# A change to a kernel

A Trainium2 kernel in raw Bass. Each change is traced through the code before it is run; then its result is given, and at the end why.

## The inputs

From the reference program:

~~~python
kernel_name = 'mk_lm_tower_d1_tok_ids1024_r4_cd6884'
~~~

The reference program's inputs, by name, type and shape:

~~~text
x: int32 [2, 2048]
L0_tok_emb_table: float32 [8000, 256]
L0_tok_Wq: float32 [6, 8, 32, 256]
L0_tok_Wk: float32 [6, 8, 32, 256]
L0_tok_Wv: float32 [6, 8, 32, 256]
L0_tok_Wo: float32 [6, 256, 256]
L0_tok_ff_w1: float32 [6, 1024, 256]
L0_tok_ff_b1: float32 [6, 1024]
L0_tok_ff_w2: float32 [6, 256, 1024]
L0_tok_ff_b2: float32 [6, 256]
L0_tok_ln1_w: float32 [6, 256]
L0_tok_ln1_b: float32 [6, 256]
L0_tok_ln2_w: float32 [6, 256]
L0_tok_ln2_b: float32 [6, 256]
L0_attn_w_q: float32 [256, 1024]
L0_attn_w_kv: float32 [256, 2048]
L0_attn_w_out: float32 [1024, 256]
L0_attn_b_out: float32 [256]
L0_attn_sort_w: float32 [1, 12, 128, 64]
L0_ffn_ln_g: float32 [256]
L0_ffn_ln_b: float32 [256]
L0_ffn_Wr: float32 [256, 7]
L0_ffn_W1: float32 [7, 256, 1024]
L0_ffn_W3: float32 [7, 256, 1024]
L0_ffn_W2: float32 [7, 1024, 256]
L0_ffn_W1s: float32 [256, 1024]
L0_ffn_W3s: float32 [256, 1024]
L0_ffn_W2s: float32 [1024, 256]
~~~

## The kernel

This version passes the check below. Parts that the changes do not touch are left out, as marked.

~~~python
from contextlib import ExitStack
import concourse.bass as bass
from concourse import mybir
F32 = mybir.dt.float32
F32R = mybir.dt.float32r
I32 = mybir.dt.int32
U32 = mybir.dt.uint32
ALU = mybir.AluOpType
ACT = mybir.ActivationFunctionType
AX = mybir.AxisListType
P = 128
D = 256
DC = D // P
N_TOK = 4096
G = 512
NG = N_TOK // G
GT = G // P
F = 1024
FC = F // P
# ... lines 20 to 22 left out
def held(eng, value):
    if not isinstance(value, int):
        value = eng.snap(value)
        eng.compute_val(value)
    return value
def tower(nc, ctx, io, x32, rows_for, acc):
    def sb(name, shape, dt=F32):
        return ctx.enter_context(nc.sbuf_tensor(name, shape, dt))
    def sem(name):
        return ctx.enter_context(nc.semaphore(name))
# ... lines 33 to 61 left out
    ps_tok = ctx.enter_context(nc.psum_tensor("t_ps_tok", [P, GT, D], F32))
    ps_feat = ctx.enter_context(nc.psum_tensor("t_ps_feat", [P, DC, G], F32))
    ps_h = ctx.enter_context(nc.psum_tensor("t_ps_h", [P, 2, G], F32))
    ps_y = ctx.enter_context(nc.psum_tensor("t_ps_y", [P, DC, G], F32))
# ... lines 66 to 158 left out
    def _(act):
# ... lines 160 to 187 left out
        def scale_second(k, l):
            count = held(act, k + 1)
# ... lines 190 to 197 left out
        def hidden(s, l, m):
            before = m >= 2 or not (isinstance(s, int) and s == 0)
            count = held(act, s * FC + (m + 1))
# ... lines 201 to 217 left out
        def body(s, l, b, par):
            two = not (isinstance(s, int) and s == 0)
            l_next, l_prev = ((s + 1) // NG) % LAYERS, (s - 1) // NG
            hidden(s, l, 0)
            hidden(s, l, 1)
            root(0, s + 1)
            hidden(s, l, 2)
            normalise(0, s + 1, 0, GT)
            hidden(s, l, 3)
            scale_first(s + 1, l_next, 1 - b)
            hidden(s, l, 4)
            hidden(s, l, 5)
            hidden(s, l, 6)
            if two:
                root(1, s - 1)
                normalise(1, s - 1, 0, GT)
            hidden(s, l, 7)
            if two:
                scale_second(s - 1, l_prev)
# ... lines 237 to 242 left out
    def _(pe):
        pe.wait_ge(eye_ready, 2)
        ident_ap = eye[:, 0, 0:P]
        for l in range(LAYERS):
# ... lines 247 to 249 left out
            for kc in range(DC):
                for hc in range(DC):
                    mm = pe.matmul(ps_h[:, l % 2, kc * D:(kc + 1) * D], a32[:, l % 2, 0, hc * D + kc * P:hc * D + (kc + 1) * P],
                                   a32[:, l % 2, 1, hc * D:(hc + 1) * D], start=(hc == 0), stop=(hc == DC - 1))
            mm.then_inc(mix_done, 1)
        for g in range(NG):
# ... lines 256 to 258 left out
            for t in range(GT):
                for c in range(DC):
                    tr = pe.transpose(ps_feat[:, c, t * P:(t + 1) * P], xn[g % 2][:, t, c * P:(c + 1) * P], ident_ap)
# ... lines 262 to 266 left out
        def mixing(k):
# ... lines 268 to 273 left out
            for t in range(GT):
                for kc in range(DC):
                    tok = slice(t * P, (t + 1) * P)
                    mm = passes(ps_tok[:, t, :], (x_hi[:, kc, tok], x_lo[:, kc, tok]),
                                (mix_hi[:, kc, :], mix_lo[:, kc, :]), kc == 0, kc == DC - 1)
            mm.then_inc(z_done, 1)
        def forward(n, k):
            pe.wait_ge(xn_ready[n], k + 1)
            for c in range(DC):
                for t in range(GT):
                    tr = pe.transpose(ps_feat[:, c, t * P:(t + 1) * P], xn[n][:, t, c * P:(c + 1) * P], ident_ap)
            tr.then_inc(fwd_done[n], 1)
        def back(k):
            pe.wait_ge(u2_ready, k + 1)
            pe.wait_ge(xn_ready[0], k + 3)
            for t in range(GT):
                for c in range(DC):
                    tr = pe.transpose(ps_tok[:, t, c * P:(c + 1) * P], u2[:, c, t * P:(t + 1) * P], ident_ap)
            tr.then_inc(back_done, 1)
        def up(s, b, par, m):
# ... lines 294 to 297 left out
            for kc in range(DC):
                mm = passes(ps_h[:, m % 2, :], (w1(w_hi, par, kc, m), w1(w_lo, par, kc, m)),
                            (a_hi[:, b, kc, :], a_lo[:, b, kc, :]), kc == 0, kc == DC - 1)
            mm.then_inc(ff1_done, 1)
        def down(s, par, k):
# ... lines 303 to 306 left out
            for oc in range(DC):
                mm = passes(ps_y[:, oc, :], (w2(w_hi, par, k, oc), w2(w_lo, par, k, oc)),
                            (h_hi[:, k, :], h_lo[:, k, :]), k == 0, k == FC - 1)
            if k == FC - 1:
                mm.then_inc(ff2_done, 1)
# ... lines 312 to 315 left out
        def body(s, l, b, par):
            two = not (isinstance(s, int) and s == 0)
            mixing(s + 1)
            pe.wait_ge(w_split, l * NG + NG)
            up(s, b, par, 0)
            up(s, b, par, 1)
            for m in range(2, FC):
                up(s, b, par, m)
                down(s, par, m - 2)
                if m == 3:
                    if isinstance(s, int) and s < 2:
                        pe.wait_ge(a32_ready, s + 1)
                    else:
                        pe.wait_ge(x_ready, s + (NG - 1))
                    forward(0, s + 1)
                if m == 5 and two:
                    back(s - 1)
            down(s, par, FC - 2)
            if two:
                pe.wait_ge(a32_ready, s + 2)
                forward(1, s - 1)
            down(s, par, FC - 1)
# ... lines 338 to 341 left out
        for t in range(GT):
            for c in range(DC):
                tr = pe.transpose(ps_tok[:, t, c * P:(c + 1) * P], u2[:, c, t * P:(t + 1) * P], ident_ap)
        tr.then_inc(back_done, 1)
# ... lines 346 to 348 left out
    def _(dve):
# ... lines 350 to 354 left out
        dve.tensor_tensor(idf[:, 2, :], idf[:, 0, :], idf[:, 1, :], ALU.add).then_inc(ids_steps, 1)
# ... lines 356 to 363 left out
        for l in range(LAYERS):
            dve.wait_ge(eye_ready, 2)
            dve.wait_ge(mix_done, l + 1)
            dve.tensor_tensor(mix[:, l, :], ps_h[:, l % 2, :], eye[:].rearrange("p a b -> p (a b)"), ALU.add).then_inc(mix_ready, 1)
# ... lines 368 to 382 left out
        def statistics(n, k):
# ... lines 384 to 390 left out
            count = held(dve, k + 1)
            dve.wait_ge(eye_ready, 2)
            dve.wait_ge(stats_done[n], count)
# ... lines 394 to 397 left out
            dve.tensor_scalar(var_eps[n][:], mv[n][:, :, 1], EPS, None, ALU.add).then_inc(ve_done[n], 1)
# ... lines 399 to 409 left out
        def residual(k, b, l):
# ... lines 411 to 413 left out
            for c in range(DC):
                ins = dve.scalar_tensor_tensor(out=u2[:, c, :], in0=ps_y[:, c, :], scalar=vec[:, l, FF_B2 + c:FF_B2 + c + 1],
                                               in1=a32[:, b, c, :], op0=ALU.add, op1=ALU.add)
# ... lines 417 to 426 left out
        def body(s, l, b, par):
            two = not (isinstance(s, int) and s == 0)
            if two:
                residual(s - 1, 1 - b, (s - 1) // NG)
            statistics(0, s + 1)
            low_hidden(s, 0)
            reciprocal(0, s + 1)
            low_hidden(s, 1)
            low_hidden(s, 2)
            split_x(s + 2)
            low_hidden(s, 3)
            split_a(s + 1, 1 - b)
            low_hidden(s, 4)
            low_hidden(s, 5)
            if two:
                statistics(1, s - 1)
            low_hidden(s, 6)
            if two:
                reciprocal(1, s - 1)
            piece(s, b, par)
            low_hidden(s, 7)
# ... lines 448 to 459 left out
HEADS = 16
DH = 64
PAIRS = HEADS // 2
LOCAL_PAIRS = 2
SORT_PAIRS = PAIRS - LOCAL_PAIRS
SEQ = 2048
BATCH = N_TOK // SEQ
BK = 32
NB = SEQ // BK
BT = P // BK
ST = SEQ // P
SG = SEQ // G
NEG = -3.4028234663852886e38
def attention(nc, ctx, io, x32):
    def sb(name, shape, dt=F32):
        return ctx.enter_context(nc.sbuf_tensor("a_" + name, shape, dt))
    def sem(name):
        return ctx.enter_context(nc.semaphore("a_" + name))
    y_hi = sb("y_hi", [P, DC, SEQ], F32R)
    y_lo = sb("y_lo", [P, DC, SEQ], F32R)
# ... lines 480 to 484 left out
    q_t = sb("q_t", [P, SEQ])
    keys = sb("keys", [P, 2, SEQ + 2])
    v_t = sb("v_t", [P, SEQ + 2 * BK])
    v_by_t = sb("v_by_t", [P, SEQ])
    k_bk = sb("k_bk", [P, BK // 2, P])
    v_bk = sb("v_bk", [P, BK // 2, P])
    v_tok = [sb(f"v_tok{i}", [P, ST, P]) for i in range(2)]
    scratch = sb("scratch", [P, 2, 1024])
    p_diag = sb("p_diag", [P, 2, 32, P])
    att_hi = sb("att_hi", [P, SEQ], F32R)
    att_lo = sb("att_lo", [P, SEQ], F32R)
    ident = sb("ident", [P, P])
    stats = q_t[:, 0:GT * 6].rearrange("p (t n) -> p t n", t=GT)
    mv = q_t[:, 64:64 + GT * 2].rearrange("p (t n) -> p t n", t=GT)
    var_eps, std, rstd, nmr = (q_t[:, 128 + 64 * n:128 + 64 * n + GT] for n in range(4))
    b_out = sb("b_out", [P, DC])
    sort_w = sb("sort_w", [P, 2, NB])
    sums = sb("sums", [P, 2, NB])
    r_log = sb("r_log", [P, NB])
    r_two = sb("r_two", [P, 2, NB])
# ... lines 505 to 509 left out
    mixed_t = scratch[:].rearrange("p a b -> p (a b)")
    x_static = scratch[:].rearrange("p a (c n) -> p a c n", c=DC)
    own_keys = keys[:, 0, 1:1 + SEQ]
    mixed_keys = keys[:, 1, 1:1 + SEQ]
    xn = [v_tok[i][:, 0:8, :].rearrange("p a b -> p (a b)").rearrange("p (t d) -> p t d", t=GT) for i in range(2)]
    values = {True: [v_tok[0], v_tok[1], k_bk], False: [v_tok[0], v_tok[1]]}
    ring = ctx.enter_context(nc.psum_tensor("a_ring", [P, 4, G], F32))
    quad = ctx.enter_context(nc.psum_tensor("a_quad", [P, 4, G], F32))
    ident_ready = sem("ident_ready")
# ... lines 519 to 534 left out
    sort_loaded = sem("sort_loaded")
    proj_done = sem("proj_done")
    proj_read = sem("proj_read")
    sums_done = sem("sums_done")
    turned = {True: sem("turned_local"), False: sem("turned_sort")}
    turned_read = {True: sem("turned_read_local"), False: sem("turned_read_sort")}
    logits_done = sem("logits_done")
    logits_read = sem("logits_read")
# ... lines 543 to 552 left out
    s_done = {k: sem("s_done_" + n) for k, n in kinds.items()}
    s_read = {k: sem("s_read_" + n) for k, n in kinds.items()}
# ... lines 555 to 562 left out
    v_by_t_ready = sem("v_by_t_ready")
    x_staged = sem("x_staged")
    pv_done = {k: sem("pv_done_" + n) for k, n in kinds.items()}
    att_hi_ready = sem("att_hi_ready")
    att_ready = sem("att_ready")
    out_done = sem("out_done")
# ... lines 569 to 584 stand in the diff
        sp.dma_start(b_out[:], io["b_out"]).then_inc(bias_loaded, 16)
# ... lines 586 to 592 stand in the diff
            sp.wait_ge(wo_ready, i + 1)
            sp.dma_start(w_stage[:], io["wa"][(i + 1) % PAIRS]).then_inc(w_loaded, 16)
        pairs(sp, start, body)
        sp.wait_ge(w_loaded, 16 * (BATCH * PAIRS + 1))
    @block.gpsimd
    def _(pool):
        pool.memset(ident[:], 0.0).then_inc(ident_ready, 1)
        pool.wait_ge(ident_ready, 1)
        pool.affine_select(out=ident[:], in_=ident[:], compare_op=ALU.not_equal, fill=1.0, base=0,
                           pattern=[[-1, P]], channel_multiplier=1).then_inc(ident_ready, 1)
# ... lines 603 to 605 left out
        pool.memset(keys[:, 0, 0:1], 0.0)
        pool.memset(keys[:, 0, SEQ + 1:], 0.0)
        pool.memset(v_t[:, 0:BK], 0.0)
        pool.memset(v_t[:, BK + SEQ:], 0.0).then_inc(pads_ready, 1)
        pool.wait_ge(bias_loaded, 16)
        def split_weights(i):
            count = held(pool, i * 16 + 16)
            pool.wait_ge(ident_ready, 2)
            pool.wait_ge(w_loaded, count)
# ... lines 615 to 617 left out
                               w_hi[:].rearrange("p a b c -> p (a b c)").bitcast(F32), ALU.subtract).then_inc(w_ready, 1)
        def split_out_weights(i):
            pool.tensor_copy(wo_hi[:], w_stage[:, 3, :]).then_inc(w_hi_done, 1)
            pool.wait_ge(w_hi_done, i * 2 + 2)
            pool.tensor_tensor(wo_lo[:], w_stage[:, 3, :], wo_hi[:].bitcast(F32), ALU.subtract).then_inc(wo_ready, 1)
        split_weights(0)
# ... lines 624 to 633 stand in the diff
                pool.tensor_copy(v_by_t[:].rearrange("p (t v) -> p v t", v=NB),
                                 v_t[:, BK:BK + SEQ].rearrange("p (v t) -> p v t", t=BK)).then_inc(v_by_t_ready, 1)
            count = held(pool, i * 8 + 8)
            pool.wait_ge(ident_ready, 2)
            pool.wait_ge(out_done, count)
            split_out_weights(i + 1)
        pairs(pool, start, body)
    @block.scalar
    def _(act):
        act.wait_ge(pads_ready, 1)
        def start(b):
            for g in range(SG):
# ... lines 646 to 649 left out
                if g >= 2:
                    act.wait_ge(fwd_done, k - 1)
                for t in range(GT):
                    ins = act.activation(xn[g % 2][:, t, :], ring[:, (g % 2) * 2 + t // 2, (t % 2) * D:(t % 2 + 1) * D], ACT.Identity,
                                         scale=rstd[:, t:t + 1], bias=nmr[:, t:t + 1])
                ins.then_inc(xn_ready, 1)
# ... lines 656 to 661 stand in the diff
                act.wait_ge(proj_done, i * 12 + (j + 1))
                src = ring[:, j % 4, :]
                if kind == 0:
                    ins = act.activation(q_t[:, g * G:(g + 1) * G], src, ACT.Copy)
                elif kind == 1:
                    nb = G // BK
                    ins = act.activation(own_keys.rearrange("p (t v) -> p v t", v=NB)[:, g * nb:(g + 1) * nb, :],
                                         src.rearrange("p (v t) -> p v t", t=BK), ACT.Copy)
# ... lines 670 to 697 stand in the diff
                if u >= 2:
                    act.wait_ge(p_ready[local], n * U + (u - 1))
                act.activation(scratch[:, u % 2, 0:2 * T * W].rearrange("p (r n) -> p r n", r=2),
                               quad[:, (u % 2) * 2:(u % 2) * 2 + 2, 0:T * W], ACT.Copy, scale=SCALE[local]).then_inc(s_read[local], 1)
            def exponent(u):
                act.wait_ge(s_sub_done[local], n * U + (u + 1))
                sc = scratch[:, u % 2, 0:2 * T * W]
# ... lines 705 to 719 stand in the diff
        pe.wait_ge(ident_ready, 2)
        pe.wait_ge(pads_ready, 1)
        def start(b):
            def back(g):
                pe.wait_ge(x_staged, b * SG + (g + 1))
                if g >= 2:
                    pe.wait_ge(xn_ready, b * SG + (g - 1))
                else:
                    pe.wait_ge(x_added, b * (PAIRS * 8) + 1)
                for t in range(GT):
                    for c in range(DC):
                        tr = pe.transpose(ring[:, (g % 2) * 2 + t // 2, (t % 2) * D + c * P:(t % 2) * D + (c + 1) * P],
                                          x_static[:, g % 2, c, t * P:(t + 1) * P], ident[:])
                tr.then_inc(back_done, 1)
            back(0)
            for g in range(SG):
# ... lines 736 to 740 left out
                else:
                    pe.wait_ge(att_ready, b * (PAIRS * 4) + 1)
                for c in range(DC):
                    for t in range(GT):
                        tr = pe.transpose(quad[:, (g % 2) * 2 + c, t * P:(t + 1) * P], xn[g % 2][:, t, c * P:(c + 1) * P], ident[:])
# ... lines 746 to 751 stand in the diff
        def passes(out, lhs, rhs, start, stop):
            pe.matmul(out, lhs[0], rhs[0], start=start, stop=False)
            pe.matmul(out, lhs[0], rhs[1], start=False, stop=False)
            return pe.matmul(out, lhs[1], rhs[0], start=False, stop=stop)
        def project(i, parts=(0, 1, 2)):
            if parts[0] == 0:
                pe.wait_ge(w_ready, i + 1)
            for j in [4 * part + g for part in parts for g in range(SG)]:
                kind, g = j // SG, j % SG
                if j >= 4:
                    pe.wait_ge(proj_read, i * 12 + (j - 3))
                for kc in range(DC):
# ... lines 764 to 801 stand in the diff
                for unit in range(4):
                    src = (k_bk, v_bk)[unit // 2]
                    count = held(pe, n * 4 + (unit - 1) if unit >= 2 else i * 4 + 1)
                    pe.wait_ge(ident_ready, 2)
                    if unit >= 2:
                        pe.wait_ge(mix_read, count)
                    else:
                        pe.wait_ge(att_ready, count)
                    for m in range(8):
                        for r in range(2):
                            at = (m % 4) * P
                            mm = pe.matmul(quad[r * DH:(r + 1) * DH, (unit % 2) * 2 + m // 4, at:at + P],
# ... lines 814 to 845 stand in the diff
                if local:
                    pe.wait_ge(s_read[local], n * U + min(u + 3, U))
                else:
                    pe.wait_ge(s_read[local], n * U + (u + 1))
                pe.wait_ge(ident_ready, 2)
                pe.wait_ge(p_ready[local], count)
                for t in range(T):
                    tile = u * T + t
                    for r in range(2):
                        for w in range(W):
                            mm = pe.matmul(quad[r * DH:(r + 1) * DH, tile // GT, (tile % GT) * P:(tile % GT + 1) * P],
# ... lines 857 to 876 stand in the diff
        dve.memset(s_max[:], 0.0).then_inc(r_max_done, 1)
        dve.memset(s_sum[:], 0.0).then_inc(x_added, 1)
        dve.memset(s_inv[:], 0.0).then_inc(att_ready, 1)
        dve.wait_ge(bias_loaded, 16)
        dve.wait_ge(pads_ready, 1)
        def start(b):
            def stage(g):
                if g >= 2:
                    dve.wait_ge(back_done, b * SG + (g - 1))
                dve.tensor_copy(x_static[:, g % 2], x32[:, :, bass.ds(b * SEQ + g * G, G)]).then_inc(x_staged, 1)
            stage(0)
            stage(1)
            for g in range(SG):
# ... lines 890 to 893 left out
                for t in range(GT):
                    ins = dve.bn_stats(stats[:, t, :], ring[:, (g % 2) * 2 + t // 2, (t % 2) * D:(t % 2 + 1) * D])
                ins.then_inc(norm_steps, 1)
                count = held(dve, k * 3 + 1)
                dve.wait_ge(ident_ready, 2)
                dve.wait_ge(norm_steps, count)
# ... lines 900 to 903 left out
                dve.tensor_scalar(var_eps, mv[:, :, 1], EPS, None, ALU.add).then_inc(ve_done, 1)
# ... lines 905 to 910 left out
                                         op0=ALU.mult, op1=ALU.mult).then_inc(nmr_done, 1)
                dve.wait_ge(y_hi_ready, k + 1)
                ys = slice(g * G, (g + 1) * G)
                dve.tensor_tensor(y_lo[:, :, ys], quad[:, (g % 2) * 2:(g % 2) * 2 + 2, :], y_hi[:, :, ys].bitcast(F32), ALU.subtract).then_inc(y_ready, 1)
                for c in range(DC):
# ... lines 916 to 926 stand in the diff
                dve.tensor_scalar(r_small[:, 1:2], r_small[:, 0:1], -1.0, None, ALU.mult).then_inc(r_neg_done, 1)
                dve.wait_ge(r_exp_done, n + 1)
                dve.reciprocal(r_small[:, 3:4], r_small[:, 2:3]).then_inc(r_inv_done, 1)
                dve.wait_ge(r_inv_done, n + 1)
                for c in range(2):
                    ins = dve.tensor_scalar(r_two[:, c, :], r_log[:], r_small[:, 3:4], None, ALU.mult)
                ins.then_inc(r_two_done, 1)
                dest_k = mixed_keys.rearrange("p (t u) -> p t u", u=NB)
                dest_v = mixed_t.rearrange("p (u t) -> p t u", t=BK)
                for unit in range(4):
                    dve.wait_ge(mix_done, n * 4 + (unit + 1))
                    for half in range(2):
                        at = (unit % 2) * 16 + half * 8
                        ins = dve.tensor_copy((dest_k, dest_v)[unit // 2][:, at:at + 8, :],
                                              quad[:, (unit % 2) * 2 + half, :].rearrange("p (t u) -> p t u", u=NB))
                    ins.then_inc(mix_read, 1)
            U, T, W = UNITS[local], TILES[local], BLOCKS[local] * BK
            for u in range(U):
                k = n * U + u
                sc = scratch[:, u % 2, 0:2 * T * W]
                rows3 = sc.rearrange("p (a w) -> p a w", w=W)
                dve.wait_ge(s_read[local], k + 1)
                if local and u == 0:
                    dve.memset(sc.rearrange("p (r t w) -> p r t w", r=2, t=T)[0:BK, :, 0, 0:BK], NEG).then_inc(s_masked, 1)
                    dve.wait_ge(s_masked, n * 2 + 1)
                if local and u == U - 1:
                    dve.memset(sc.rearrange("p (r t w) -> p r t w", r=2, t=T)[P - BK:P, :, T - 1, 2 * BK:3 * BK], NEG).then_inc(s_masked, 1)
                    dve.wait_ge(s_masked, n * 2 + 2)
                mx, sm, iv = (x[:, 0:2 * T] for x in (s_max, s_sum, s_inv))
                dve.tensor_reduce(mx, rows3, AX.X, ALU.max).then_inc(s_max_done[local], 1)
                dve.wait_ge(s_max_done[local], k + 1)
                dve.tensor_tensor(rows3, rows3, mx.unsqueeze(2).to_broadcast([P, 2 * T, W]), ALU.subtract).then_inc(s_sub_done[local], 1)
                dve.wait_ge(s_exp_done[local], k + 1)
                dve.tensor_reduce(sm, rows3, AX.X, ALU.add).then_inc(s_sum_done[local], 1)
# ... lines 961 to 963 left out
                dve.tensor_tensor(rows3, rows3, iv.unsqueeze(2).to_broadcast([P, 2 * T, W]), ALU.mult).then_inc(s_norm_done[local], 1)
                dve.wait_ge(s_norm_done[local], k + 1)
                if u >= 2:
                    dve.wait_ge(pv_done[local], n * U + (u - 1))
                for j in range(BT):
# ... lines 969 to 975 stand in the diff
            at = (i // PAIRS) * SEQ
            dve.wait_ge(bias_added, (i // PAIRS) * SG + SG)
            for j in range(8):
                g, oc = j // 2, j % 2
                dve.wait_ge(out_done, i * 8 + (j + 1))
                xs = x32[:, oc, bass.ds(at + g * G, G)]
                dve.tensor_tensor(xs, ring[:, j % 4, :], xs, ALU.add).then_inc(x_added, 1)
        pairs(dve, start, body)
E = 7
CAP = 732
ET = -(-CAP // P)
# ... lines 987 to 989 left out
NT = N_TOK // P
# ... lines 991 to 993 left out
def experts(nc, ctx, io, x32, rows_for, acc):
    def sb(name, shape, dt=F32):
        return ctx.enter_context(nc.sbuf_tensor("e_" + name, shape, dt))
    def sem(name):
        return ctx.enter_context(nc.semaphore("e_" + name))
# ... lines 999 to 1012 left out
    ident = sb("ident", [P, P])
# ... lines 1014 to 1033 left out
    before = sb("before", [DH, 2 * NT, ES])
# ... lines 1035 to 1042 left out
    ps = ctx.enter_context(nc.psum_tensor("e_ps", [P, 8, G], F32))
# ... lines 1044 to 1057 left out
    logits_done = sem("logits_done")
# ... lines 1059 to 1074 left out
    turned = sem("turned")
# ... lines 1076 to 1087 left out
    JS = NG
    def jobs(eng, body):
        body(0, 0, None, None)
        body(1, 1, None, (0, 0, None))
        with eng.Fori(1, JS // 2 - 1) as i:
# ... lines 1093 to 1097 left out
        with eng.Fori(1, E - 1) as e:
# ... lines 1099 to 1118 left out
    def _(sp):
# ... lines 1120 to 1142 left out
        with sp.Fori(0, E - 1) as e:
            sp.wait_ge(tok_done, e + 1)
            sp.wait_ge(gate_steps, e * 3 + 3)
            sp.wait_ge(turned, e * 3 + 3)
# ... lines 1147 to 1150 left out
    def _(pool):
        pool.memset(ident[:], 0.0).then_inc(iota_done, 1)
# ... lines 1153 to 1156 left out
        pool.affine_select(out=ident[:], in_=ident[:], compare_op=ALU.not_equal, fill=1.0, base=0,
# ... lines 1158 to 1176 left out
        per = -(-len(sends) // (JS - 2))
        for j in range(JS):
            for k, t in sends[j * per:(j + 1) * per]:
# ... lines 1180 to 1186 left out
            pool.dma_start(acc[j * G:(j + 1) * G, :].rearrange("(t p) d -> p t d", p=P), yo[:, 0:GT, :],
                           accum_op=ALU.add).then_inc(y_sent, 16)
        def body(e, more):
            if more:
                for m in range(FC):
                    low_weights(e * FC + (2 * FC + m), m)
            pool.wait_ge(y_read, e + (JS + 1))
            for t in range(ET):
                count = held(pool, e * (16 * ET) + 16 * (JS + t))
                pool.wait_ge(iota_done, 2)
                pool.wait_ge(y_sent, count)
                n = P if t < ET - 1 else LAST_ROWS
                pool.indirect_dma_start(out=acc[:, :], in_=yo[0:n, t, :], in_offset=None,
                                        out_offset=bass.IndirectOffsetOnAxis(ap=tok[0:n, t:t + 1].bitcast(U32), axis=0),
                                        compute_op=ALU.add).then_inc(y_sent, 16)
        with pool.Fori(0, E - 1) as e:
# ... lines 1203 to 1205 left out
    def _(act):
# ... lines 1207 to 1226 left out
        def read_turned(e, q):
            act.wait_ge(turned, e * 3 + (q + 1))
            n = 2 * P if q < 2 else CAP - 4 * P
            for c in range(DC):
                ins = act.activation(f32[:, c, q * 2 * P:q * 2 * P + n], ps[:, 7, c * 2 * P:c * 2 * P + n], ACT.Identity,
                                     scale=ln_g[:, c:c + 1], bias=ln_b[:, c:c + 1])
            ins.then_inc(f32_ready, 1)
        def high_weights(j, e, m):
            first = FC if e is None else e * FC + 2 * FC
            act.wait_ge(w_loaded[m % 2], (first + m) // 2 * 16 + 16)
            act.wait_ge(down_done, j * FC + (m + 1))
            act.activation(w_hi[:, m, :], w_stage[:, m % 2, :], ACT.Copy).then_inc(w_hi_done, 1)
        def result(j, b, e):
            act.wait_ge(down_done, j * FC + FC)
            if e is None:
# ... lines 1242 to 1244 left out
                act.activation(yo[:, 0:GT, :].rearrange("p t d -> p (t d)"), ps[:, bank:bank + 2, :].rearrange("p a b -> p (a b)"), ACT.Copy).then_inc(y_read, 1)
            else:
                act.wait_ge(gate_ready, e + 2)
                act.wait_ge(y_sent, 16 * JS + (16 * ET) * e)
                for t in range(ET):
                    n = P if t < ET - 1 else LAST_ROWS
                    ins = act.activation(yo[0:n, t, :], ps[0:n, 4 + t // 2, (t % 2) * D:(t % 2 + 1) * D], ACT.Copy, scale=gate[0:n, t:t + 1])
# ... lines 1252 to 1254 left out
        def body(j, b, e, last):
            for m in range(FC):
                k = j * FC + m
                if e is None:
                    act.wait_ge(up_done, part(j, e, m + 1))
                    if not (is_first(j) and m < 2):
                        act.wait_ge(prod_done, part(j, e, m - 1))
                    act.activation(s32[:, m % 2, :], ps[:, (m % 2) * 2, :], ACT.Silu).then_inc(silu_done, 1)
                else:
                    for h in range(2):
                        act.wait_ge(up_done, part(j, e, m, h + 1))
                        act.wait_ge(prod_done, part(j, e, m, h - 1))
                        act.activation(s32[:, h, 0:HALF], ps[:, 2 * h, 0:HALF], ACT.Silu).then_inc(silu_done, 1)
                if m == 0 and last:
                    result(*last)
                act.wait_ge(prod_done, part(j, e, m + 1))
                if not (is_first(j) and m < 2):
                    act.wait_ge(down_done, k - 1)
                n = G if e is None else CAP
                act.activation(g_hi[:, m % 2, 0:n], g32[:, 0:n], ACT.Copy).then_inc(g_hi_ready, 1)
                if has_next(j, e) and m >= 1:
                    high_weights(j, e, m - 1)
                if has_next(j, e) and 4 <= m < 7:
                    if m == 4 and e is not None:
                        act.wait_ge(f_ready, j + 1)
                    read_turned(0 if e is None else e + 1, m - 4)
# ... lines 1281 to 1283 left out
    def _(pe):
        pe.wait_ge(consts_ready, 1)
        def back(g):
# ... lines 1287 to 1289 left out
            for t in range(GT):
                for c in range(DC):
                    tr = pe.transpose(ps[:, (g % 2) * 2 + t // 2, (t % 2) * D + c * P:(t % 2) * D + (c + 1) * P],
                                      x32[:, c, g * G + t * P:g * G + (t + 1) * P], ident[:])
            tr.then_inc(back_done, 1)
        def logits(g):
            pe.wait_ge(feat_ready, g + 1)
            pe.wait_ge(small_loaded, 48)
            for t in range(GT):
                for c in range(DC):
                    at = (g * GT + t) * ES
                    mm = pe.matmul(ps[:, 6, at:at + E], x32[:, c, g * G + t * P:g * G + (t + 1) * P], w_r[:, c, :],
                                   start=(c == 0), stop=(c == DC - 1))
            mm.then_inc(logits_done, 1)
        back(0)
        for g in range(NG):
# ... lines 1306 to 1310 left out
            for c in range(DC):
                for t in range(GT):
                    tr = pe.transpose(ps[:, 4 + c, t * P:(t + 1) * P], rec[:, g * GT + t, c * P:(c + 1) * P], ident[:])
# ... lines 1314 to 1321 left out
        def up(j, b, e, m):
# ... lines 1323 to 1336 left out
            for h, (bank, at, n) in enumerate(halves):
# ... lines 1338 to 1340 left out
                for which_w, w in enumerate((w1, w3)):
                    for kc in range(DC):
                        rhs = [f[:, par, kc, at:at + n] for f in (f_hi, f_lo)]
                        mm = passes(ps[:, bank + which_w, 0:n], (w(w_hi, m, kc), w(w_lo, m, kc)), rhs, kc == 0, kc == DC - 1)
                mm.then_inc(up_done, 1)
        def down(j, b, e, m):
# ... lines 1347 to 1358 left out
            for t in range(GT if e is None else ET):
                n = P if t < ET - 1 else LAST_ROWS
                g = [x[:, m % 2, t * P:t * P + n] for x in (g_hi, g_lo)]
                mm = passes(ps[0:n, y_bank(j, b, e) + t // 2, (t % 2) * D:(t % 2 + 1) * D], g, (w2(w_hi, m), w2(w_lo, m)),
                            m == 0 and t % 2 == 0, m == FC - 1, True)
            mm.then_inc(down_done, 1)
        def turn(e, q):
            if q == 0:
                pe.wait_ge(xr_loaded, e * 32 + 32)
                if isinstance(e, int) and e == 0:
                    pe.wait_ge(y_read, JS - 2)
                else:
                    pe.wait_ge(f32_ready, e * 3)
            else:
                pe.wait_ge(f32_ready, e * 3 + q)
            for c in range(DC):
                for t in (2 * q, 2 * q + 1):
                    n = P if t < ET - 1 else LAST_ROWS
                    tr = pe.transpose(ps[:, 7, c * 2 * P + (t % 2) * P:c * 2 * P + (t % 2) * P + n], xr[0:n, t, c * P:(c + 1) * P], ident[0:n, 0:n])
            tr.then_inc(turned, 1)
        def body(j, b, e, last):
            for m in range(FC):
                up(j, b, e, m)
                if m >= 1:
                    down(j, b, e, m - 1)
                elif last:
                    down(*last, FC - 1)
                if has_next(j, e) and 4 <= m < 7:
                    turn(0 if e is None else e + 1, m - 4)
            if is_first(j):
                pe.wait_ge(hot_ready, 1)
                for x in range(ES):
                    mm = pe.matmul(ps[0:2 * NT, 7, x:x + 1], hot[:].rearrange("p k t x -> p (k t) x")[:, :, x], ones[:, 0:1], start=True, stop=True)
                mm.then_inc(tot_done, 1)
                pe.wait_ge(before_ready, 1)
                pe.matmul(ps[:, 7, :], below[:], hot[:].rearrange("p k t x -> p (k t x)"), start=True, stop=False)
                pe.matmul(ps[:, 7, :], ones[0:2 * NT, :], before[:].rearrange("p k x -> p (k x)"), start=False, stop=True).then_inc(pos_done, 1)
# ... lines 1396 to 1504 left out
        def body(j, b, e, last):
            for m in range(FC):
                k = j * FC + m
                if not (is_first(j) and m == 0):
                    dve.wait_ge(g_hi_ready, k)
                    dve.wait_ge(g_lo_ready, k)
                if e is None:
                    dve.wait_ge(silu_done, part(j, e, m + 1))
                    dve.tensor_tensor(g32[:, 0:G], s32[:, m % 2, :], ps[:, (m % 2) * 2 + 1, :], ALU.mult).then_inc(prod_done, 1)
                    n = G
                else:
                    for h in range(2):
                        dve.wait_ge(silu_done, part(j, e, m, h + 1))
                        dve.tensor_tensor(g32[:, h * HALF:(h + 1) * HALF], s32[:, h, 0:HALF], ps[:, 2 * h + 1, 0:HALF], ALU.mult).then_inc(prod_done, 1)
                    n = CAP
                dve.wait_ge(g_hi_ready, k + 1)
                dve.tensor_tensor(g_lo[:, m % 2, 0:n], g32[:, 0:n], g_hi[:, m % 2, 0:n].bitcast(F32), ALU.subtract).then_inc(g_lo_ready, 1)
                if m == 6 and has_next(j, e):
                    split_expert(0 if e is None else e + 1)
                if m == 1:
                    if e is not None:
                        gates(e)
                    elif not is_last_shared(j):
                        split_block(j + 1, 1 - b)
                if m == 5 and e is not None:
                    pass_gates(e)
            if is_first(j):
                places()
        jobs(dve, body)
def program(nc, io, acc):
    rows_for = nc.dram_tensor("rows_for", (E * CAP, REC), F32, kind="Internal").ap()
    with ExitStack() as ctx:
        x32 = ctx.enter_context(nc.sbuf_tensor("x32", [P, DC, N_TOK], F32))
# ... lines 1538 to 1604 left out
~~~

## The check

Each version is built for the chip and then run in the instruction-level simulator with its race detector on. The run must end, and the outputs must be finite and agree with the reference within bounds. A version can fail by a data race, a semaphore race, a deadlock, NaN or inf, wrong values, a read of memory that it has not written, or a refusal by the build. The simulator fills memory that was never written with NaN and refuses most reads of bytes that still belong to an earlier tile.

## Change 1, to the kernel above

~~~diff
--- before.py
+++ after.py
@@ -569,16 +569,20 @@
     x_added = sem("x_added")
     UNITS = {True: 4, False: 2}
     TILES = {True: ST // 4, False: ST // 2}
+    PER = {True: 12, False: 16}
     BLOCKS = {True: 3, False: 2}
     SCALE = {True: 1.0, False: DH ** -0.5}
     def pairs(eng, start, body):
         with eng.Fori(0, BATCH) as b:
             start(b)
-            with eng.Fori(0, LOCAL_PAIRS) as c:
-                body(b * PAIRS + c, b * LOCAL_PAIRS + c, True, True)
+            i, n, m = b * PAIRS, b * LOCAL_PAIRS, b * SORT_PAIRS
+            body(i, n, True, (n + 1, True))
+            body(i + 1, n + 1, True, (m, False))
             with eng.Fori(0, SORT_PAIRS - 1) as c:
-                body(b * PAIRS + c + LOCAL_PAIRS, b * SORT_PAIRS + c, False, True)
-            body(b * PAIRS + (PAIRS - 1), b * SORT_PAIRS + (SORT_PAIRS - 1), False, False)
+                body(b * PAIRS + c + LOCAL_PAIRS, b * SORT_PAIRS + c, False, (b * SORT_PAIRS + c + 1, False))
+            body(i + (PAIRS - 1), m + (SORT_PAIRS - 1), False, None)
+    def bank_of(c):
+        return c % 4 if c < 4 else (c + 2) % 4
     block = ctx.enter_context(nc.Block())
     @block.sync
     def _(sp):
@@ -586,7 +590,7 @@
         sp.dma_start(w_stage[:], io["wa"][0]).then_inc(w_loaded, 16)
         def start(b):
             pass
-        def body(i, n, local, more):
+        def body(i, n, local, then):
             if not local:
                 sp.wait_ge(r_max_done, n + 1)
                 sp.dma_start(sort_w[:], io["sort_w"][n % SORT_PAIRS]).then_inc(sort_loaded, 16)
@@ -624,10 +628,10 @@
         split_out_weights(0)
         def start(b):
             pass
-        def body(i, n, local, more):
+        def body(i, n, local, then):
             pool.wait_ge(proj_done, i * 12 + 12)
             split_weights(i + 1)
-            if more:
+            if then and not then[1]:
                 count = held(pool, i * 12 + 24)
                 pool.wait_ge(ident_ready, 2)
                 pool.wait_ge(proj_read, count)
@@ -656,6 +660,7 @@
                 act.wait_ge(fwd_done, k + 1)
                 act.activation(y_hi[:, :, g * G:(g + 1) * G], quad[:, (g % 2) * 2:(g % 2) * 2 + 2, :], ACT.Copy).then_inc(y_hi_ready, 1)
             read_projection(b * PAIRS)
+            read_turned(b * LOCAL_PAIRS, True, 0, 4)
         def read_projection(i, parts=(0, 1, 2)):
             for j in [4 * part + g for part in parts for g in range(SG)]:
                 kind, g = j // SG, j % SG
@@ -670,28 +675,27 @@
                 else:
                     ins = act.activation(v_t[:, BK + g * G:BK + (g + 1) * G], src, ACT.Copy)
                 ins.then_inc(proj_read, 1)
-        def body(i, n, local, more):
-            per = 12 if local else 16
-            dests = values[True] if local else [k_bk, v_tok[0], v_bk]
-            def read_turned(first, last):
-                for c in range(first, last):
-                    act.wait_ge(turned[local], n * per + (c + 1))
-                    dest = dests[c // 4] if c < 12 else v_tok[1]
-                    act.activation(dest[:, (c % 4) * 4:(c % 4) * 4 + 4, :].rearrange("p a b -> p (a b)"), ring[:, c % 4, :], ACT.Copy)\
-                       .then_inc(turned_read[local], 1)
-            read_turned(0, 12)
+        def read_turned(n, local, first, last):
+            dests = values[True] if local else [k_bk, v_tok[0], v_bk, v_tok[1]]
+            for c in range(first, last):
+                act.wait_ge(turned[local], n * PER[local] + (c + 1))
+                act.activation(dests[c // 4][:, (c % 4) * 4:(c % 4) * 4 + 4, :].rearrange("p a b -> p (a b)"), ring[:, bank_of(c), :], ACT.Copy)\
+                   .then_inc(turned_read[local], 1)
+        def body(i, n, local, then):
             if not local:
                 for r in range(2):
                     act.wait_ge(logits_done, n * 2 + (r + 1))
                     act.activation(r_log[r * DH:(r + 1) * DH, :], ring[r * DH:(r + 1) * DH, r, 0:NB], ACT.Relu).then_inc(logits_read, 1)
+                read_turned(n, local, 4, 6)
                 act.wait_ge(r_neg_done, n + 1)
                 act.activation(r_log[:], r_log[:], ACT.Exp, bias=r_small[:, 1:2], accum_out=r_small[:, 2:3]).then_inc(r_exp_done, 1)
+                read_turned(n, local, 6, 12)
                 act.wait_ge(r_turned, n + 1)
                 for copy in range(2):
                     rows = slice(copy * NB, (copy + 1) * NB)
                     ins = act.activation(r_diag[rows, :, rows], ring[rows, 2, 0:P].rearrange("p (r u) -> p r u", r=2), ACT.Copy)
                 ins.then_inc(r_ready, 1)
-                read_turned(12, 16)
+                read_turned(n, local, 12, 16)
             U, T, W = UNITS[local], TILES[local], BLOCKS[local] * BK
             def read_scores(u):
                 act.wait_ge(s_done[local], n * U + (u + 1))
@@ -705,15 +709,21 @@
                 act.activation(sc, sc, ACT.Exp).then_inc(s_exp_done[local], 1)
             read_scores(0)
             read_scores(1)
+            if local:
+                read_turned(n, local, 4, 8)
             for u in range(U):
                 exponent(u)
+                if local and u == 0:
+                    read_turned(n, local, 8, 12)
                 if u + 2 < U:
                     read_scores(u + 2)
-                if more and u >= U - 2:
+                if then and u >= U - 2:
                     read_projection(i + 1, (0,) if u == U - 2 else (1, 2))
             for g in range(SG):
                 act.wait_ge(pv_done[local], n * U + (g * U // SG + 1))
                 act.activation(att_hi[:, g * G:(g + 1) * G], quad[:, g, :], ACT.Copy).then_inc(att_hi_ready, 1)
+            if then:
+                read_turned(*then, 0, 4)
         pairs(act, start, body)
     @block.tensor
     def _(pe):
@@ -746,6 +756,8 @@
                 tr.then_inc(fwd_done, 1)
             pe.wait_ge(y_ready, b * SG + SG)
             project(b * PAIRS)
+            pe.wait_ge(proj_read, b * (PAIRS * 12) + 12)
+            turn(b * LOCAL_PAIRS, True, 0, 4)
         def around(h, bk):
             first = keys[h, 0, bk:bk + 3]
             return bass.AP(tensor=first.tensor, offset=first.offset, ap=[first.ap[0], [1, 3], [NB, BK]])
@@ -764,38 +776,63 @@
                     mm = passes(ring[:, j % 4, :], (w_hi[:, kind, kc, :], w_lo[:, kind, kc, :]),
                                 (y_hi[:, kc, g * G:(g + 1) * G], y_lo[:, kc, g * G:(g + 1) * G]), kc == 0, kc == DC - 1)
                 mm.then_inc(proj_done, 1)
-        def body(i, n, local, more):
-            per = 12 if local else 16
-            pe.wait_ge(proj_read, i * 12 + 12)
+        def turn(n, local, first, last):
+            for c in range(first, last):
+                if c >= 4:
+                    pe.wait_ge(turned_read[local], n * PER[local] + max(c - 3, 4))
+                for k in range(4):
+                    t = 4 * (c % 4) + k
+                    if local:
+                        src = v_t[:, (c // 4) * BK + t * P:(c // 4) * BK + (t + 1) * P]
+                    else:
+                        src = (own_keys, v_t[:, BK:BK + SEQ], v_by_t[:], mixed_t)[c // 4][:, t * P:(t + 1) * P]
+                    tr = pe.transpose(ring[:, bank_of(c), k * P:(k + 1) * P], src, ident[:])
+                tr.then_inc(turned[local], 1)
+        def logits(i, n):
+            pe.wait_ge(sums_done, n * 2 + 2)
+            pe.wait_ge(sort_loaded, n * 16 + 16)
+            for r in range(2):
+                count = held(pe, i * 8 + (r + 6))
+                pe.wait_ge(ident_ready, 2)
+                pe.wait_ge(x_added, count)
+                h = slice(r * DH, (r + 1) * DH)
+                pe.matmul(ring[h, r, 0:NB], sums[h, 0, :], sort_w[h, 0, :], start=True, stop=False)
+                pe.matmul(ring[h, r, 0:NB], sums[h, 1, :], sort_w[h, 1, :], start=False, stop=True).then_inc(logits_done, 1)
+        def scores(i, n, local, u):
+            U, T, W = UNITS[local], TILES[local], BLOCKS[local]
+            if u >= 2 or local:
+                count = held(pe, n * U + (u - 1) if u >= 2 else i * 4 + 1)
+                pe.wait_ge(ident_ready, 2)
+                pe.wait_ge(s_read[local] if u >= 2 else att_ready, count)
+            for t in range(u * T, (u + 1) * T):
+                for r in range(2):
+                    h = slice(r * DH, (r + 1) * DH)
+                    for j in range(BT):
+                        bk = t * BT + j
+                        if local:
+                            rhs = around(h, bk)
+                        else:
+                            rhs = keys[h, :, 1 + bk:1 + bk + SEQ - NB + 1:NB]
+                        out = quad[j * BK:(j + 1) * BK, (u % 2) * 2 + r, (t % T) * W * BK:(t % T + 1) * W * BK]
+                        mm = pe.matmul(out.rearrange("p (a b) -> p a b", b=BK), q_t[h, bk * BK:(bk + 1) * BK], rhs, start=True, stop=True)
+            mm.then_inc(s_done[local], 1)
+        def body(i, n, local, then):
+            U, T, W = UNITS[local], TILES[local], BLOCKS[local]
+            if local:
+                scores(i, n, local, 0)
+                scores(i, n, local, 1)
             pe.wait_ge(x_added, i * 8 + 1)
-            def turn(c, sources):
-                if c >= 4:
-                    pe.wait_ge(turned_read[local], n * per + (c - 3))
-                for k, src in enumerate(sources):
-                    tr = pe.transpose(ring[:, c % 4, k * P:(k + 1) * P], src, ident[:])
-                tr.then_inc(turned[local], 1)
             if local:
-                for w in range(3):
-                    for c in range(4):
-                        turn(4 * w + c, [v_t[:, w * BK + t * P:w * BK + (t + 1) * P] for t in range(4 * c, 4 * c + 4)])
+                turn(n, local, 4, 12)
+                scores(i, n, local, 2)
+                scores(i, n, local, 3)
             else:
-                for c in range(4):
-                    turn(c, [own_keys[:, m * P:(m + 1) * P] for m in range(4 * c, 4 * c + 4)])
-                for c in range(4):
-                    turn(4 + c, [v_t[:, BK + t * P:BK + (t + 1) * P] for t in range(4 * c, 4 * c + 4)])
-                pe.wait_ge(v_by_t_ready, n + n // SORT_PAIRS + LOCAL_PAIRS)
-                for c in range(4):
-                    turn(8 + c, [v_by_t[:, m * P:(m + 1) * P] for m in range(4 * c, 4 * c + 4)])
-                pe.wait_ge(sums_done, n * 2 + 2)
-                pe.wait_ge(sort_loaded, n * 16 + 16)
-                for r in range(2):
-                    count = held(pe, n * per + (9 + r))
-                    pe.wait_ge(ident_ready, 2)
-                    pe.wait_ge(turned_read[False], count)
-                    h = slice(r * DH, (r + 1) * DH)
-                    pe.matmul(ring[h, r, 0:NB], sums[h, 0, :], sort_w[h, 0, :], start=True, stop=False)
-                    pe.matmul(ring[h, r, 0:NB], sums[h, 1, :], sort_w[h, 1, :], start=False, stop=True).then_inc(logits_done, 1)
-                pe.wait_ge(turned_read[False], n * per + 12)
+                turn(n, local, 4, 6)
+                pe.wait_ge(logits_read, n * 2 + 2)
+                turn(n, local, 6, 8)
+                pe.wait_ge(v_by_t_ready, n + 1)
+                turn(n, local, 8, 12)
+                pe.wait_ge(turned_read[False], n * PER[False] + 9)
                 pe.wait_ge(r_two_done, n + 1)
                 pe.transpose(ring[:, 2, 0:P], r_two[:].rearrange("p a b -> p (a b)"), ident[:]).then_inc(r_turned, 1)
                 pe.wait_ge(r_ready, n + 1)
@@ -814,32 +851,13 @@
                                            src[:, (unit % 2) * 8 + m, r * DH:(r + 1) * DH], r_diag[:, r, :], start=True, stop=True)
                     mm.then_inc(mix_done, 1)
                 pe.wait_ge(mix_read, n * 4 + 4)
-                for c in range(4):
-                    if c < 3:
-                        pe.wait_ge(logits_read, n * 2 + 2)
-                    turn(12 + c, [mixed_t[:, t * P:(t + 1) * P] for t in range(4 * c, 4 * c + 4)])
-            U, T, W = UNITS[local], TILES[local], BLOCKS[local]
-            for u in range(U):
-                if u >= 2 or local:
-                    count = held(pe, n * U + (u - 1) if u >= 2 else i * 4 + 1)
-                    pe.wait_ge(ident_ready, 2)
-                    pe.wait_ge(s_read[local] if u >= 2 else att_ready, count)
-                for t in range(u * T, (u + 1) * T):
-                    for r in range(2):
-                        h = slice(r * DH, (r + 1) * DH)
-                        for j in range(BT):
-                            bk = t * BT + j
-                            if local:
-                                rhs = around(h, bk)
-                            else:
-                                rhs = keys[h, :, 1 + bk:1 + bk + SEQ - NB + 1:NB]
-                            out = quad[j * BK:(j + 1) * BK, (u % 2) * 2 + r, (t % T) * W * BK:(t % T + 1) * W * BK]
-                            mm = pe.matmul(out.rearrange("p (a b) -> p a b", b=BK), q_t[h, bk * BK:(bk + 1) * BK], rhs, start=True, stop=True)
-                mm.then_inc(s_done[local], 1)
-            pe.wait_ge(turned_read[local], n * per + per)
+                turn(n, local, 12, 16)
+                scores(i, n, local, 0)
+                scores(i, n, local, 1)
+            pe.wait_ge(turned_read[local], n * PER[local] + PER[local])
             if not local:
                 pe.wait_ge(r_ready, n + 1)
-            if more:
+            if then:
                 project(i + 1, (0,) if local else (0, 1))
             for u in range(U):
                 count = held(pe, n * U + (u + 1))
@@ -857,20 +875,25 @@
                                            values[local][w][:, tile, r * DH:(r + 1) * DH], p_diag[:, u % 2, (r * T + t) * W + w, :],
                                            start=(w == 0), stop=(w == W - 1))
                 mm.then_inc(pv_done[local], 1)
-                if more and u < U - 1 - local:
+                if then and u < U - 1 - local:
                     project(i + 1, (u + 1 if local else 2,))
+            if then:
+                pe.wait_ge(proj_read, i * 12 + 24)
+                turn(*then, 0, 4)
             pe.wait_ge(att_ready, i * 4 + 5)
             pe.wait_ge(wo_ready, i + 1)
             for j in range(8):
                 g, oc = j // 2, j % 2
                 if j < 4:
-                    if more:
-                        pe.wait_ge(proj_read, i * 12 + 24)
+                    if then:
+                        pe.wait_ge(turned_read[then[1]], then[0] * PER[then[1]] + (j + 1))
                 else:
                     pe.wait_ge(x_added, i * 8 + (j - 2))
                 cols = slice(g * G, (g + 1) * G)
                 passes(ring[:, j % 4, :], (wo_hi[:, oc * P:(oc + 1) * P], wo_lo[:, oc * P:(oc + 1) * P]),
                        (att_hi[:, cols], att_lo[:, cols]), True, True).then_inc(out_done, 1)
+            if then and not then[1]:
+                logits(i, then[0])
         pairs(pe, start, body)
     @block.vector
     def _(dve):
@@ -916,11 +939,8 @@
                     xs = x32[:, c, bass.ds(b * SEQ + g * G, G)]
                     ins = dve.tensor_scalar(xs, xs, b_out[:, c:c + 1], None, ALU.add)
                 ins.then_inc(bias_added, 1)
-        def body(i, n, local, more):
+        def body(i, n, local, then):
             if not local:
-                for k, src in enumerate((q_t[:].rearrange("p (v t) -> p v t", t=BK), own_keys.rearrange("p (t v) -> p v t", v=NB))):
-                    dve.wait_ge(proj_read, i * 12 + 4 * (k + 1))
-                    dve.tensor_reduce(sums[:, k, :], src, AX.X, ALU.add).then_inc(sums_done, 1)
                 dve.wait_ge(logits_read, n * 2 + 2)
                 dve.tensor_reduce(r_small[:, 0:1], r_log[:], AX.X, ALU.max).then_inc(r_max_done, 1)
                 dve.wait_ge(r_max_done, n + 2)
@@ -969,7 +989,13 @@
                     rows = slice(j * BK, (j + 1) * BK)
                     ins = dve.transpose(p_diag[rows, u % 2, 0:2 * T * BLOCKS[local], rows], sc[rows, :].rearrange("p (n k) -> p n k", k=BK))
                 ins.then_inc(p_ready[local], 1)
+            def bucket_sums(k):
+                src = (q_t[:].rearrange("p (v t) -> p v t", t=BK), own_keys.rearrange("p (t v) -> p v t", v=NB))[k]
+                dve.wait_ge(proj_read, i * 12 + (16 + 4 * k))
+                dve.tensor_reduce(sums[:, k, :], src, AX.X, ALU.add).then_inc(sums_done, 1)
             for g in range(SG):
+                if then and not then[1] and g % 2 == 0:
+                    bucket_sums(g // 2)
                 dve.wait_ge(att_hi_ready, i * 4 + (g + 1))
                 cols = slice(g * G, (g + 1) * G)
                 dve.tensor_tensor(att_lo[:, cols], quad[:, g, :], att_hi[:, cols].bitcast(F32), ALU.subtract).then_inc(att_ready, 1)
~~~

### Trace

1. Hunks, in order.
 - Setup: `PER`; `pairs` unrolls the two local pairs and passes `then` = (next n, next local); `bank_of` gives ring banks.
 - SP and pool: signatures; the `v_by_t` copy runs only when the next pair is a sort pair.
 - Scalar: `read_turned` is hoisted, its chunks 0..3 move to the previous body or `start`, the rest are interleaved.
 - Tensor: `turn`, `logits`, `scores` become functions. Chunks 0..3 and the logits run one body early, and local scores 0 and 1 precede chunks 4..11.
 - Vector: the sums move to the tail of the previous body (`bucket_sums`).

2. `pairs`. For b=0 the calls are i=0, n=0, then (1,True); i=1, n=1, then (0,False); sort i=2..6 with n=0..4, then (1..5,False); i=7, n=5, None. For b=1, m=6 and n starts at 2 for local. All five engines share the sequence.

3. Is `bank_of` safe against `max(c - 3, 4)`? Chunks 0..3 use banks 0..3; 4,5→2,3; 6,7→0,1; 8,9→2,3; 10,11→0,1; 12,13→2,3; 14,15→0,1. Chunk 4 reuses chunk 2's bank (read 3 needed, 4 waited). Chunk 8 reuses bank 2 of chunk 4: needs 5, waits 5. Chunk 11 needs 8, waits 8. Chunk 14 needs 11, waits 11. Both engines call the same function.

4. Do early chunks overwrite unread projections? `pe.wait_ge(proj_read, i * 12 + 24)` means all twelve reads of pair i+1 have happened; `start` waits b*96+12. Ring is free and q_t, keys and v_t of the next pair are complete. This also replaces the removed body-top `proj_read` wait.

5. Output projection. Bank j holds chunk j for j<4, and `turned_read[then[1]]` at `then[0] * PER + (j + 1)` frees exactly it. j=4 waits x_added i*8+2: the memset gives 1 and j=0 gives the second. When `then` is None, the `turned_read` wait for PER=16 already covered every bank.

6. Logits write banks 0 and 1, last used by j=4 and j=5. Their adds bring x_added to i*8+6 and i*8+7; r=0 waits i*8+6, r=1 waits i*8+7. The next body waits (i+1)*8+1, all eight adds, before chunks 4 and 5 enter banks 2 and 3. Chunks 6 and 7 enter banks 0 and 1 only after `logits_read` n*2+2.

7. `r_turned` uses bank 2, last held by chunk 8; the wait of n*16+9 is its read. Chunk 12 enters bank 2 after `r_ready`, whose increment follows the copies from bank 2. Question: the removed wait for 12 guarded `v_bk` (chunks 8..11) before mixing. Scalar issues `read_turned(n, local, 6, 12)` before the r_diag copies. The ScalarE queue is strict FIFO, as the Trainium skill's PSUM page says, and increments on those engine instructions fire at completion, so `r_ready` stands behind chunk 11's read. Closed by `pe.wait_ge(r_ready, n + 1)`.

8. Local scores 0 and 1 go into quad early. `att_ready` i*4+1 is the memset plus four per earlier pair, so every att_lo read of quad is over, and att_hi reads preceded those. Scores 2 waits the first s_read, scores 3 the second. PV 0 writes bank 0 after s_read 3, when scores 2 has been read; PV 1 waits 4.

9. Scratch: `read_scores(0)` in a local body used to come after twelve turned reads. Can it now overwrite scratch that vector still transposes from the previous pair? It waits `s_done`, whose matmul waited `att_ready`; those att_lo instructions follow the p_diag transposes on the vector queue. After `start`, x_static was last read by tensor transposes preceding the scores. No overlap.

10. Destinations. For a local next, chunks 0..3 land in v_tok[0]; for sort, in k_bk. The transposes follow the last PV of pair i in TensorE order, and scalar waits `turned`, so the old values have no reader. In `start`, v_tok[0] aliases xn[0], whose transposes came earlier on tensor. Local k_bk (8..11) and v_tok[1] (4..7) are also covered by turns after the old PV. PV waits `turned_read` at 12 or 16.

11. Sums. k=0 waits proj_read i*12+16 = (i+1)*12+4, q_t complete; k=1 waits +8, own_keys complete. Increments are two per sort pair, and PE waits n*2+2. The next write of sums follows vector's `logits_read` wait of the pair between. The next q_t write by scalar follows an `s_sub_done` behind these reductions in vector order.

12. `v_by_t_ready`: bodies i=1..6 copy, six per batch, so sort n is served by n+1; the old formula counted seven plus offset. The old v_by_t was read before project(i+1). v_t cannot be rewritten for i+2 before PE has passed this wait in body i+1.

13. sort_w: SP loads pair n after r_max_done n+1 (memset plus n pairs), so logits n-1 are finished. Does SP reach that load while PE stands in body i's `logits`? Beyond the `r_max_done` wait of a sort body, in body i SP needs only wo_ready i+1, supplied by pool after out i-1. So sort_loaded reaches n*16+16 without PE leaving body i.

14. Deadlock, local body: scalar reads scores 0,1, then chunks 4..7, exponent(0), chunks 8..11, scores 2. PE issues scores 0,1, chunks 4..11 (chunk 11 needs read 8, available), scores 2,3. Vector needs only s_read for its first subtraction. Projection parts keep their places: PE part 1 needs part 0 reads, made at u=2, whose exponent needs no later PV.

15. Deadlock, sort body: scalar reads logits, chunks 4,5, waits r_neg_done (vector, after logits_read), exponent, chunks 6..11. PE chunk 8 needs read 5, present; chunk 10 needs 7, which comes once vector finishes the negation. At the tail scalar reads both projection parts before att_hi, so `bucket_sums` never waits on anything behind it. PE issues the early turn before `att_ready`, and scalar reads it after att_hi; no cycle.

16. Build: operands are the same slices as before, no SBUF or PSUM is added, and nested names resolve when called. Two inlined local bodies and longer `then` expressions add register and code load; the printed lines cannot bound that.

17. Forecast: every moved read has a covering count. The riskiest new access is mixing from `v_bk` without the wait for 12, closed by `r_ready` behind chunk 11's read on scalar; next the early logits, closed by x_added i*8+6 and +7. A pass is expected.

Verdict before the run: it passes the check (chance of passing: 87 in 100).

### Result

The version passed the check.

## Why change 1 passed

A near version failed with a data race:

~~~text
PsumBankConflict: PSUM bank conflict (core 0): PE WRITE(a_ring) and the earlier Activation READ(a_ring) both use PSUM bank 2, partitions 0-31, and nothing orders them: the earlier instruction is Activation instruction #1501 and engine PE is only synchronized with Activation instructions through #1498.
Prior Instruction I-5700 : ACT Activation wait:S[a_turned_local]>=R[Activation_tmp_5697] out=[dt.float32@a_v_tok0_set+1024:[[2048, 128], [1, 512]]] in=[dt.float32@a_ring_set+1024:[[2048, 128], [1, 512]], 0, 1, 0] func=ActivationFunctionType.Copy  update:S[a_turned_read_local]++1
[cut]
~~~

From that version to this one:

~~~diff
--- before.py
+++ after.py
@@ -779,6 +779,6 @@
         def turn(n, local, first, last):
             for c in range(first, last):
-                if c >= 8:
-                    pe.wait_ge(turned_read[local], n * PER[local] + (c - 3))
+                if c >= 4:
+                    pe.wait_ge(turned_read[local], n * PER[local] + max(c - 3, 4))
                 for k in range(4):
                     t = 4 * (c % 4) + k
~~~

The easiest place to break is the new bank order. `bank_of` sends chunks 4 and 5 to ring banks 2 and 3, which chunks 2 and 3 filled. For `c >= 4` the line `pe.wait_ge(turned_read[local], n * PER[local] + max(c - 3, 4))` waits for four reads at chunk 4, where three are needed, and for four at chunk 5, where four are needed. Plain `c - 3` would give only 1 and 2. From chunk 8 on, `c - 3` names exactly the bank's last reader, except at chunk 12 of a sort pair, where the r_diag copies read bank 2 later and `r_ready` covers them.

The near version waited only from `c >= 8`. Its message names an Activation read of ring offset 1024 into `a_v_tok0` offset 1024, which is local chunk 2 in bank 2, against a PE write there. The writer is not named; likely it is chunk 4 of the first local pair after `start`. PE is synchronised through #1498, which fits the last projection read, with #1501 two reads after chunk 0's. There `start` turns chunks 0 to 3 and, in the near version, no `turned_read` wait follows before chunk 8. Later pairs had the output projection's waits up to `then[0] * PER[then[1]] + (j + 1)`.

The deciding rule, from the message and the PSUM page of the Trainium skill: two engines' accesses to one bank and quadrant must be ordered.

On a chip. No chip run of this version is shown, and a pass in the simulator leaves that open.

The trace in hindsight. The forecast was right. Step 3 decided it: "Chunk 4 reuses chunk 2's bank (read 3 needed, 4 waited)" is most likely the pair behind the near version's message, which names the read of chunk 2 but not the writing chunk. It did not single out the path from `start`, where this wait alone protects the bank, but the count covers that path too. In the simulator the result settles the possible deadlocks of steps 13 to 15 and the register and code load left open in step 16. Step 16 rested partly on what the printed lines cannot bound.

To carry over. When PSUM chunks are remapped to other banks and the first ones move into an earlier stage, recount for each chunk which read last freed its bank, and do so on the prologue path separately, where the steady loop's other waits are absent.
